# A change to a kernel

A Trainium2 kernel in raw Bass. Each change is traced through the code before it is run; then its result is given, and at the end why.

## The inputs

The reference program's inputs, by name, type and shape:

~~~text
x: float32 [128, 64, 256]
cond_2048: float32 [128, 512]
itok_S_0_1023: int32 [64]
mask_BxS_ik0: int32 [128, 64]
L0_cond_norm_scale: float32 [256]
L0_cond_norm_bias: float32 [256]
L0_cond_Wq: float32 [256, 256]
L0_cond_bq: float32 [256]
L0_cond_Wk: float32 [256, 256]
L0_cond_bk: float32 [256]
L0_cond_Wv: float32 [256, 256]
L0_cond_bv: float32 [256]
L0_cond_film_emb_W: float32 [512, 512]
L0_cond_film_emb_b: float32 [512]
L0_cond_film_norm_scale: float32 [256]
L0_cond_film_norm_bias: float32 [256]
L0_cond_film_out_W: float32 [256, 256]
L0_cond_film_out_b: float32 [256]
L1_cond_W_ada: float32 [512, 768]
L1_cond_b_ada: float32 [768]
L1_cond_gamma: float32 [256]
L1_cond_beta: float32 [256]
L1_cond_W_in: float32 [256, 1024]
L1_cond_conv_w: float32 [512, 1, 4]
L1_cond_conv_b: float32 [512]
L1_cond_W_xp: float32 [512, 96]
L1_cond_W_dt: float32 [64, 512]
L1_cond_b_dt: float32 [512]
L1_cond_A_log: float32 [512, 16]
L1_cond_D_param: float32 [512]
L1_cond_W_out: float32 [512, 256]
~~~

## The kernel

This version passes the check below. Parts that the changes do not touch are left out, as marked.

~~~python
from contextlib import ExitStack
import concourse.bass as bass
from concourse import mybir
ALU = mybir.AluOpType
ACT = mybir.ActivationFunctionType
AX = mybir.AxisListType
F32 = mybir.dt.float32
I32 = mybir.dt.int32
P = 128
BATCH, STEPS, D = 128, 64, 256
COND = 512
HEADS = 16
DH = D // HEADS
FB = D // P
TILES = BATCH * STEPS // P
SEQS = P // STEPS
DI, DS, DTR, TAPS = 512, 16, 64, 4
CB = DI // P
KC = COND // P
T = 4
CHUNKS = STEPS // T
TOK = T * P
ITEMS = DS * T
GROUP = 4
HALF = T // 2
BLOCK = GROUP * HALF
BLOCKS = ITEMS // BLOCK
HTOK = HALF * P
DECAY_BANKS = 4
ON_SCALAR = (1, 3, 5, 16, 26, 36, 45, 47, 49, 51, 53, 55, 57, 59, 61, 63)
RING = 8
LAG = 5
EPS = 1e-5
XRING = 10
AHEAD = 2
MRING = 4
STAGES = 8
FIN = 8
def build(nc, x, cond, itok, mask, norm_scale, norm_bias, Wq, bq, Wk, bk, Wv, bv,
# ... lines 40 to 43 left out
    resid = nc.dram_tensor("resid", (BATCH * STEPS, D), F32, kind="Internal").ap()
    normed = nc.dram_tensor("normed", (BATCH * STEPS, D), F32, kind="Internal").ap()
    ssm_out = nc.dram_tensor("ssm_out", (BATCH, STEPS, D), F32, kind="Internal").ap()
    resid_seq = resid.rearrange("(b t) f -> b t f", t=STEPS)
    normed_seq = normed.rearrange("(b t) f -> b t f", t=STEPS)
    with ExitStack() as ctx:
        def sem(name):
            return ctx.enter_context(nc.semaphore(name))
        def sb(name, shape, stack=ctx, dt=F32):
            return stack.enter_context(nc.sbuf_tensor(name, shape, dt))
        ident = sb("ident", [P, P])
# ... lines 55 to 59 left out
        eye_sum = sb("eye_sum", [P, 2 * DS])
        w_out = sb("w_out", [P, CB, D])
        d_diag = sb("d_diag", [P, CB, P])
# ... lines 63 to 65 left out
        conv_bias, dt_bias, d_col = (col[:, 4 * i:4 * i + 4] for i in range(3))
        ns_col, nb_col, bk_col, fns_col, fnb_col = (col[:, 12 + 2 * i:14 + 2 * i] for i in range(5))
        fb_col = col[:, 22:26]
        mod_scale = sb("mod_scale", [P, D])
        mod_shift = sb("mod_shift", [P, D])
# ... lines 71 to 119 left out
        x1 = sb("x1", [P, 2, D], attn_mem)
# ... lines 121 to 123 left out
        xg = sb("xg", [P, T, D], ssm_mem)
# ... lines 125 to 134 left out
        bc = sb("bc", [P, 2, T, 2 * DS], ssm_mem)
        tap = sb("tap", [P, TOK], ssm_mem)
        bcT = sb("bcT", [P, TOK], ssm_mem)
        decay = sb("decay", [P, 2, GROUP, CB, HTOK], ssm_mem)
        scaled = sb("scaled", [P, RING, DI], ssm_mem)
# ... lines 140 to 147 left out
        bank = [ctx.enter_context(nc.psum_tensor(f"bank{i}", [P, 512], F32)) for i in range(8)]
# ... lines 149 to 154 left out
        s_cols = sem("columns_loaded")
        s_attn_w = sem("attention_weights_loaded")
        s_cond = sem("conditioning_loaded")
        s_ssm_w = sem("mamba_weights_loaded")
        s_pool = sem("pool_constants")
# ... lines 160 to 163 left out
        s_step = sem("vector_setup_steps")
# ... lines 165 to 170 left out
        S = {n: sem(n) for n in names}
        s_x1_out = [sem(f"x1_stored{i}") for i in range(2)]
        s_xh_out = [sem(f"xh_stored{i}") for i in range(2)]
        block = ctx.enter_context(nc.Block())
        def apart(eng):
            eng.sem_inc(s_apart, 1)
        def later(eng, s, tile, need=1):
            eng.wait_ge(s, tile + need)
        def reuse(eng, s, tile, slots):
            if tile >= slots:
                eng.wait_ge(s, tile + (1 - slots))
        def attention_iterations(eng, iteration):
            for j in range(TILES + STAGES - 1):
                iteration(j, [s for s in range(STAGES) if 0 <= j - s < TILES])
        s_xg = sem("rows_gathered")
        s_side_filled = sem("side_filled")
        s_side_moved = [sem(f"side_moved{i}") for i in range(2)]
        s_modulated = sem("modulated")
        s_carried = sem("conv_carry_copied")
        s_tapmul = sem("conv_tap_products_gpsimd")
        s_tapadd = sem("conv_taps_added_gpsimd")
        s_tap0 = sem("conv_first_tap")
        s_xs, s_zs = sem("xs_ready"), sem("zs_ready")
        s_softexp, s_dt = sem("softplus_steps"), sem("dt_ready")
        s_dtxT = sem("dt_times_x")
# ... lines 196 to 206 left out
        s_prep = sem("mamba_constants")
# ... lines 208 to 218 left out
        def at(start, *slots):
            return tuple(start + s for s in slots)
        SLOTS = {"dtr": at(B1, 13, 14), "out1": at(B3, 9, 10, 11), "dt0": at(B1, 18), "z0": at(B1, 16, 17),
# ... lines 222 to 226 left out
        POOL_TAPS = [(m, k) for m in range(CB) for k in range(TAPS - 1)]
        POOL_TAP_SLOTS = at(46, *range(2 * len(POOL_TAPS)))
        SILU = B1 + 9
        MOVE_AFTER = {"dtr": 2, "bcT": 2}
        X_COPY = tuple(SLOTS[f"x{t}"][0] + 1 for t in range(T))
        MODULATE, CARRY, LN = at(0, 14, 18), B1 + 9, B1 + 36
        SOFTPLUS = at(B1, *range(39, 39 + 2 * CB))
        ROWS = {"out1": B3 + 12, "out0": B3 + 0}
        BODIES = range(CHUNKS + 1)
        FIRST = [(0, "h0"), (0, "h1"), (0, "u0"), (0, "u1"), (0, "u2"), (0, "u3"), (1, "h0"), (1, "h1"), (1, "u0"),
                 (1, "u1"), (0, "z0"), (0, "z1"), (0, "dtr"), (0, "dt0"), (1, "u2"), (0, "dt1"), (1, "u3"), (0, "dt2"),
                 (0, "bcT"), (0, "dt3"), (0, "bc"), (0, "z2"), (0, "z3"), (0, "x0"), (0, "x1")]
        FIRST_SIDES = [(k, job) for k, job in FIRST if job[0] != "z"]
        BY_VECTOR = [(k, job) for k, job in FIRST if (k, job) in ((1, "u2"), (1, "u3")) or job[0] == "z"]
        def chunk_at(c, i, position):
            k = c + 2 - position // ITEMS
            return k if position % ITEMS == i and 0 <= k < CHUNKS else None
        SEQUENCE = {(job, k): n for n, (k, job) in enumerate(FIRST_SIDES)}
        COMPLETED = {(job, k): n for n, (k, job) in enumerate(FIRST)}
        for c in BODIES:
            for i in range(ITEMS):
# ... lines 248 to 253 left out
        def side_turn(k, job):
            return SEQUENCE[job, k] % 2, SEQUENCE[job, k] // 2
        def side_of(k, job):
            if job[0] == "z" and k == 0:
                return dec_bank[int(job[1])]
            return side_bank[side_turn(k, job)[0]]
        def filled(eng, k, job):
            eng.wait_ge(s_side_filled, COMPLETED[job, k] + 1)
        def moved(eng, k, job):
            b, turn = side_turn(k, job)
            eng.wait_ge(s_side_moved[b], turn + 1)
        def side_free(eng, k, job):
            b, turn = side_turn(k, job)
            if turn > 0:
                eng.wait_ge(s_side_moved[b], turn)
        def reached(eng, s, value):
            if value > 0:
                eng.wait_ge(s, value)
        def hidden(k):
            return scaled[:, RING - FB:, :] if k == 0 else hT[:, :, :]
        def modulations(k):
            return 0 if k == 0 else 2 * FB + 2 * (k - 1)
        def taps_of(k):
            return POOL_TAPS if k != 1 else [(m, j) for m, j in POOL_TAPS if m >= HALF]
        def taps_to(k):
            return sum(len(taps_of(p)) for p in range(k))
        def taps_added(eng, k):
            eng.wait_ge(s_tapadd, taps_to(k + 1))
            if k == 1:
                eng.wait_ge(s_tap_v, HALF * (TAPS - 1))
        def softplus_steps(k):
            return k * (CB + 1) - (k > 0)
        def scanned(c):
            return 0 <= c < CHUNKS
        def item_of(i):
            block, k = i // BLOCK, i % BLOCK
            return block % (DS // GROUP) * GROUP + k % GROUP, block // (DS // GROUP) * HALF + k // GROUP
        def index_of(n, t):
            return (t // HALF * (DS // GROUP) + n // GROUP) * BLOCK + t % HALF * GROUP + n % GROUP
        def state_of(n, t):
            return fresh[:, n % GROUP, :] if t % HALF == 0 else state[:, n, :]
        def scalings(on_scalar, i):
            return sum((k in ON_SCALAR) == on_scalar for k in range(i))
        def scaled_item(eng, c, i):
            if i < 0:
                c, i = c - 1, i + ITEMS
            if c < 0:
                return
            on_scalar = i in ON_SCALAR
            eng.wait_ge(s_scaled_a if on_scalar else s_scaled_p,
                        c * scalings(on_scalar, ITEMS) + scalings(on_scalar, i) + 1)
        def scaling(eng, c, i):
            n, t = item_of(i)
            if scalings(i in ON_SCALAR, i) == 0:
                moved(eng, c, "bc")
            eng.wait_ge(s_state, c * ITEMS + i + 1)
            reached(eng, s_summed, c * ITEMS + i + 1 - RING)
            return scaled[:, i % RING, :], state_of(n, t), bc[:, c % 2, t, DS + n:DS + n + 1]
        def attention_over(eng):
            for q in range(2):
                eng.wait_ge(s_x1_out[q], 16 * TILES // 2 + 16)
                eng.wait_ge(s_xh_out[q], 16 * TILES // 2 + 16)
        def mamba_sync(sp):
            attention_over(sp)
            sp.wait_ge(s_step, 5)
            def gather(c):
                for t in range(T):
                    row = sp.value_load(order[0:1, bass.ds(c * T + t, 1)], min_val=0, max_val=STEPS - 1)
                    sp.dma_start(xg[:, t:t + 1, :], normed_seq[:, bass.ds(row, 1), :]).then_inc(s_xg, 16)
            gather(0)
            for k in range(2):
                filled(sp, k, "h1")
                apart(sp)
                gather(k + 1)
            def store_rows(c, q):
                sp.wait_ge(s_yo, c * 2 + q + 1)
                apart(sp)
                sp.dma_start(ssm_out[:, bass.ds(c * T + 2 * q, 2), :], yo[:, q, :, :]).then_inc(s_y_out[q], 16)
            def prefetch_resid():
                sp.wait_ge(s_state, (CHUNKS - 1) * ITEMS)
                sp.wait_ge(s_summed, (CHUNKS - 1) * ITEMS)
                moved(sp, CHUNKS - 1, "x3")
                for g in range(STEPS // FIN):
                    sp.dma_start(fin_r[:, g * FIN:(g + 1) * FIN, :], resid_seq[:, g * FIN:(g + 1) * FIN, :])\
                        .then_inc(s_fin_r, 16)
# ... lines 339 to 351 left out
        def final_rows(eng, first):
            for q in range(2):
                eng.wait_ge(s_y_out[q], 16 * CHUNKS + 16)
            for g in range(first, STEPS // FIN, 2):
                for t in range(g * FIN, (g + 1) * FIN):
                    row = eng.value_load(order[0:1, t:t + 1], min_val=0, max_val=STEPS - 1)
                    eng.dma_start(fin_y[:, t:t + 1, :], ssm_out[:, bass.ds(row, 1), :]).then_inc(s_fin_y[g], 16)
            for g in range(first, STEPS // FIN, 2):
                eng.wait_ge(s_sum, g + 1)
                eng.dma_start(out[:, g * FIN:(g + 1) * FIN, :], fin_r[:, g * FIN:(g + 1) * FIN, :]).then_inc(s_out, 16)
        def mamba_gpsimd(gp):
            attention_over(gp)
            gp.memset(raw[:, :, 0:(TAPS - 1) * P], 0.0).then_inc(s_carried, 1)
            gp.memset(state[:, :, :], 0.0).then_inc(s_zeroed, 1)
            def modulate(c, step):
                if step == 0:
                    gp.wait_ge(s_xg, (c + 1) * 16 * T)
                    gp.tensor_tensor(xg[:, :, :], xg[:, :, :], mod_scale[:, None, :].to_broadcast([P, T, D]),
                                     ALU.mult).then_inc(s_modulated, 1)
                else:
                    gp.wait_ge(s_modulated, modulations(c) + 1)
                    gp.tensor_tensor(xg[:, :, :], xg[:, :, :], mod_shift[:, None, :].to_broadcast([P, T, D]),
                                     ALU.add).then_inc(s_modulated, 1)
            def scale_state(c, i):
                dst, h, cn = scaling(gp, c, i)
                apart(gp)
                gp.tensor_scalar(dst, h, cn, 1.0, ALU.mult, ALU.mult).then_inc(s_scaled_p, 1)
            def add_tap(k, which, step):
                m, j = POOL_TAPS[which]
                if (m, j) not in taps_of(k):
                    return
                done = taps_to(k) + taps_of(k).index((m, j))
                x = xs[k % 2][:, m, :]
                if step == 0:
# ... lines 386 to 389 left out
                    gp.tensor_scalar(tap[:, :], raw[:, m, j * P:j * P + TOK], taps[:, m, j:j + 1], 1.0,
                                     ALU.mult, ALU.mult).then_inc(s_tapmul, 1)
                else:
                    gp.wait_ge(s_tapmul, done + 1 - len(POOL_TAPS))
                    gp.tensor_tensor(x, x, tap[:, :], ALU.add).then_inc(s_tapadd, 1)
            def softplus_times_x(k, m, step):
                v = dtT[k % 2][:, m, :]
                if step == 0:
                    gp.wait_ge(s_softexp, softplus_steps(k + 1))
                    gp.tensor_tensor(v, v, tmp[:, m, :], ALU.add).then_inc(s_dt, 1)
                else:
                    gp.wait_ge(s_dt, k * CB + m + 1)
                    gp.tensor_tensor(tmp[:, m, :], v, xs[k % 2][:, m, :], ALU.mult).then_inc(s_dtxT, 1)
            def carry(k):
                taps_added(gp, k)
                apart(gp)
                gp.tensor_copy(raw[:, :, 0:(TAPS - 1) * P], raw[:, :, TOK:TOK + (TAPS - 1) * P])\
                    .then_inc(s_carried, 1)
            def slot(c, i):
                if scanned(c) and i not in ON_SCALAR:
                    scale_state(c, i)
                for step, position in enumerate(POOL_TAP_SLOTS):
                    k = chunk_at(c, i, position)
                    if k is not None:
                        add_tap(k, step // 2, step % 2)
                k = chunk_at(c, i, CARRY)
                if k is not None:
                    carry(k)
                for step, position in enumerate(MODULATE):
                    k = chunk_at(c, i, position)
                    if k is not None:
                        modulate(k, step)
                for step, position in enumerate(SOFTPLUS):
                    k = chunk_at(c, i, position)
                    if k is not None:
                        softplus_times_x(k, step // 2, step % 2)
            for step in range(2):
                modulate(1, step)
            for which, (m, j) in enumerate(POOL_TAPS):
                if m == HALF:
                    for step in range(2):
                        add_tap(1, which, step)
            for c in BODIES:
                for i in range(ITEMS):
                    slot(c, i)
        def mamba_tensor(pe):
            attention_over(pe)
            pe.wait_ge(s_prep, 1)
            def turn_decay(c, i):
                n, t = item_of(i)
                pe.wait_ge(s_decay, (c * BLOCKS + i // BLOCK) * GROUP * CB + n % GROUP * CB + CB)
                reached(pe, s_state, c * ITEMS + i + 1 - DECAY_BANKS)
                if c == 0 and i < DECAY_BANKS:
                    pe.wait_ge(s_z0, i + 1)
                for m in range(CB):
                    mm = pe.transpose(dec_bank[i % DECAY_BANKS][:, m * P:(m + 1) * P],
                                      decay[:, i // BLOCK % 2, n % GROUP, m, t % HALF * P:(t % HALF + 1) * P],
                                      ident[:, :])
                mm.then_inc(s_turned, 1)
            def sum_state(c, i):
                n, t = item_of(i)
                scaled_item(pe, c, i)
                for m in range(CB):
                    mm = pe.matmul(y_bank[t % HALF][:, m * P:(m + 1) * P], scaled[:, i % RING, m * P:(m + 1) * P],
                                   ident[:, :], is_transpose=True, start=False, stop=(n == DS - 1),
                                   skip_group_check=True)
                mm.then_inc(s_summed, 1)
            def skip_term(c, t):
                if t == 0:
                    pe.wait_ge(s_xs, c + 1)
                reached(pe, s_gated, c * T + t - HALF + 1)
                for m in range(CB):
                    mm = pe.matmul(y_bank[t % HALF][:, m * P:(m + 1) * P], d_diag[:, m, :],
                                   xs[c % 2][:, m, t * P:(t + 1) * P],
                                   start=(m == 0), stop=False, skip_group_check=True)
                mm.then_inc(s_skip, 1)
            def fill(k, job, piece):
                pieces = len(SLOTS[job])
                side = side_of(k, job)
                if piece == 0 and (job, k) in SEQUENCE:
                    side_free(pe, k, job)
                kind, b = (job[:-1], int(job[-1])) if job[-1].isdigit() else (job, 0)
                x = xs[k % 2]
                if kind == "out":
                    if piece == 0:
                        pe.wait_ge(s_gated, k * T + 2 * b + 2)
                    both = [(q, m) for q in range(2) for m in range(CB)]
                    for q, m in both[piece * 3:piece * 3 + 3]:
                        t = 2 * b + q
                        mm = pe.matmul(side[:, q * D:(q + 1) * D], zs[k % 2][:, m, t * P:(t + 1) * P], w_out[:, m, :],
                                       start=(m == 0), stop=(m == CB - 1))
                elif kind == "z":
                    mm = pe.matmul(side[:, :], w_in[:, piece, DI + b * P:DI + (b + 1) * P], hidden(k)[:, piece, :],
                                   start=(piece == 0), stop=(piece == FB - 1))
                elif kind == "h":
                    pe.wait_ge(s_modulated, FB + b + 1 if k == 0 else modulations(k + 1))
                    for t in range(T):
                        mm = pe.transpose(side[:, t * P:(t + 1) * P], xg[:, t, b * P:(b + 1) * P], ident[:, :])
                elif kind == "u":
                    if piece == 0:
                        moved(pe, k, "h1")
                    mm = pe.matmul(side[:, :], w_in[:, piece, b * P:(b + 1) * P], hidden(k)[:, piece, :],
                                   start=(piece == 0), stop=(piece == FB - 1))
                elif kind == "dtr":
                    pe.wait_ge(s_xs, k + 1)
                    for g in range(P // DTR):
                        m = 2 * piece + g
                        mm = pe.matmul(side[g * DTR:(g + 1) * DTR, :], w_xp[:, m, 0:DTR], x[:, m, :],
                                       start=(piece == 0), stop=(piece == pieces - 1), skip_group_check=True)
                elif kind == "bcT":
                    for g in (2 * piece, 2 * piece + 1):
                        mm = pe.matmul(side[g * 2 * DS:(g + 1) * 2 * DS, :], w_xp[:, g, DTR:DTR + 2 * DS],
                                       x[:, g, :], start=True, stop=True, tile_position=(0, g * 2 * DS))
                elif kind == "bc":
                    if piece == 0:
                        moved(pe, k, "bcT")
                    for t in (2 * piece, 2 * piece + 1):
                        mm = pe.matmul(side[:, t * 2 * DS:(t + 1) * 2 * DS], bcT[:, t * P:(t + 1) * P], eye_sum[:, :],
                                       start=True, stop=True)
                elif kind == "dt":
                    moved(pe, k, "dtr")
                    mm = pe.matmul(side[:, :], w_dt[:, b * P:(b + 1) * P], dtrT[:, :], start=True, stop=True)
                elif kind == "x":
                    pe.wait_ge(s_dtxT, (k + 1) * CB)
                    for m in range(CB):
                        mm = pe.transpose(side[:, m * P:(m + 1) * P], tmp[:, m, b * P:(b + 1) * P], ident[:, :])
                if piece == pieces - 1:
                    mm.then_inc(s_side_filled, 1)
            SKIPS = [index_of(0, t) + LAG - 1 for t in range(T)]
            def slot(c, i):
                if i + 2 < ITEMS:
                    if scanned(c):
                        turn_decay(c, i + 2)
                elif scanned(c + 1):
                    turn_decay(c + 1, i + 2 - ITEMS)
                if scanned(c) and i in SKIPS:
                    skip_term(c, SKIPS.index(i))
                for job in SLOTS:
                    for piece, position in enumerate(SLOTS[job]):
                        k = chunk_at(c, i, position)
                        if k is not None:
                            fill(k, job, piece)
                if i >= LAG and scanned(c):
                    sum_state(c, i - LAG)
                if i < LAG and scanned(c - 1):
                    sum_state(c - 1, i - LAG + ITEMS)
            for k, job in FIRST:
                for piece in range(len(SLOTS[job])):
                    fill(k, job, piece)
                if (k, job) == (0, "x1"):
                    turn_decay(0, 0)
                    turn_decay(0, 1)
            for c in BODIES:
                for i in range(ITEMS):
                    slot(c, i)
        def mamba_scalar(act):
            attention_over(act)
            act.wait_ge(s_ssm_w, 16 * 7)
            def make_decay(c, block, e):
                half, n, m = block // (DS // GROUP), block % (DS // GROUP) * GROUP + e // CB, e % CB
                reached(act, s_turned, c * ITEMS + (block - 2) * BLOCK + GROUP + e // CB + 1)
                if block == 0 and e < CB:
                    act.wait_ge(s_dt, c * CB + m + 1)
                act.activation(decay[:, block % 2, e // CB, m, :], dtT[c % 2][:, m, half * HTOK:(half + 1) * HTOK],
                               ACT.Exp, scale=decay_rate[:, m, n:n + 1]).then_inc(s_decay, 1)
            def move(k, job):
# ... lines 556 to 562 left out
                elif kind == "u":
                    if k == 1:
                        act.wait_ge(s_carry0, b + 1)
                    elif b == 0:
                        act.wait_ge(s_carried, max(k, 1))
                    ins = act.activation(raw[:, b, (TAPS - 1) * P:], side[:, :], ACT.Copy)
                elif kind == "dtr":
# ... lines 570 to 590 left out
            def scale_state(c, i):
                dst, h, cn = scaling(act, c, i)
                act.activation(dst, h, ACT.Copy, scale=cn).then_inc(s_scaled_a, 1)
            flat = tmp[:, :, :].rearrange("p a b -> p (a b)")
            def silu_x(k):
                taps_added(act, k)
                x = xs[k % 2][:, :, :].rearrange("p a b -> p (a b)")
                act.activation(x, x, ACT.Silu).then_inc(s_xs, 1)
            def silu_z(k):
                if k == 0:
                    act.wait_ge(s_z0, CB)
                else:
                    for b in range(CB):
                        moved(act, k, f"z{b}")
                z = zs[k % 2][:, :, :].rearrange("p a b -> p (a b)")
                act.activation(z, z, ACT.Silu).then_inc(s_zs, 1)
            def softplus_log(k):
                act.wait_ge(s_softexp, softplus_steps(k) + CB)
                act.activation(flat, flat, ACT.Ln, bias=1.0).then_inc(s_softexp, 1)
            def slot(c, i):
                for e in (2 * (i % BLOCK), 2 * (i % BLOCK) + 1):
                    if i // BLOCK + 1 < BLOCKS:
                        if scanned(c):
                            make_decay(c, i // BLOCK + 1, e)
                    elif scanned(c + 1):
                        make_decay(c + 1, 0, e)
                if i < 2 and scanned(c - 1) and i - 2 + ITEMS in ON_SCALAR:
                    scale_state(c - 1, i - 2 + ITEMS)
                if i >= 2 and scanned(c) and i - 2 in ON_SCALAR:
                    scale_state(c, i - 2)
                for job in SLOTS:
                    k = chunk_at(c, i, SLOTS[job][-1] + MOVE_AFTER.get(job, 1))
                    if k is not None and job[:3] != "out" and job[0] != "x":
                        move(k, job)
                for start, silu in ((SILU, silu_x), (SILU + B1, silu_z)):
                    k = chunk_at(c, i, start)
                    if k is not None:
                        silu(k)
                k = chunk_at(c, i, LN)
                if k is not None:
                    softplus_log(k)
# ... lines 632 to 642 left out
            act.wait_ge(s_prep_a, 2)
            for e in range(GROUP * CB):
                make_decay(0, 0, e)
            for c in BODIES:
                for i in range(ITEMS):
                    slot(c, i)
            final_rows(act, 1)
        def mamba_vector(ve):
            attention_over(ve)
            ve.wait_ge(s_ssm_w, 16 * 7)
            for m in range(CB):
                ve.tensor_scalar(d_diag[:, m, :], ident[:, :], d_col[:, m:m + 1], 1.0, ALU.mult, ALU.mult)\
                    .then_inc(s_step, 1)
            ve.tensor_reduce(eye_sum[:, :], ident[:, :].rearrange("p (g e) -> p e g", e=2 * DS), AX.X, ALU.add)\
                .then_inc(s_step, 1)
            ve.wait_ge(s_step, 19 + 5)
            ve.sem_inc(s_prep, 1)
            def keep_state(c, i):
                n, t = item_of(i)
                h = state[:, n, :] if t % HALF == 0 else fresh[:, n % GROUP, :]
                ve.wait_ge(s_turned, c * ITEMS + i + 1)
                reached(ve, s_state, c * ITEMS + i + 1 - GROUP)
                ve.tensor_tensor(dec_bank[i % DECAY_BANKS][:, :], dec_bank[i % DECAY_BANKS][:, :], h, ALU.mult)\
                    .then_inc(s_kept, 1)
            def feed_state(c, i):
                n, t = item_of(i)
                if n == 0:
                    moved(ve, c, f"x{t}")
                ve.wait_ge(s_kept, c * ITEMS + i + 1)
                scaled_item(ve, c, i - (BLOCK if t % HALF == 0 else ITEMS // 2))
                ve.scalar_tensor_tensor(state_of(n, t), dtx[c % 2][:, t, :], bc[:, c % 2, t, n:n + 1],
                                        dec_bank[i % DECAY_BANKS][:, :], ALU.mult, ALU.add).then_inc(s_state, 1)
            def gate(c, t):
                if t == 0:
                    ve.wait_ge(s_zs, c + 1)
                ve.wait_ge(s_summed, c * ITEMS + index_of(DS - 1, t) + 1)
                z = zs[c % 2][:, :, t * P:(t + 1) * P]
                ve.tensor_tensor(z, y_bank[t % HALF][:, :].rearrange("p (a b) -> p a b", b=P), z, ALU.mult)\
                    .then_inc(s_gated, 1)
            def rows(k, job):
                q = int(job[-1])
                filled(ve, k, job)
                ve.wait_ge(s_y_out[q], k * 16 + 16)
                ve.tensor_tensor(yo[:, q, :, :], side_of(k, job)[:, :].rearrange("p (a b) -> p a b", b=D),
                                 mod_gate[:, None, :].to_broadcast([P, 2, D]), ALU.mult)\
                    .then_inc(s_side_moved[side_turn(k, job)[0]], 1)
                moved(ve, k, job)
                ve.sem_inc(s_yo, 1)
            def copy_x(k, t):
                filled(ve, k, f"x{t}")
                ve.tensor_copy(dtx[k % 2][:, t, :], side_of(k, f"x{t}")[:, :])\
                    .then_inc(s_side_moved[side_turn(k, f"x{t}")[0]], 1)
# ... lines 695 to 717 left out
            def first_modulation():
                blocks = [xg[:, :, b * P:(b + 1) * P] for b in range(FB)]
                ve.wait_ge(s_xg, 16 * T)
                for b, g in enumerate(blocks):
                    ve.tensor_tensor(g, g, mod_scale[:, None, b * P:(b + 1) * P].to_broadcast([P, T, P]), ALU.mult)\
                        .then_inc(s_modulated, 1)
                for b, g in enumerate(blocks):
                    ve.wait_ge(s_modulated, b + 1)
                    ve.tensor_tensor(g, g, mod_shift[:, None, b * P:(b + 1) * P].to_broadcast([P, T, P]), ALU.add)\
                        .then_inc(s_modulated, 1)
            def first_taps(k, m, s_added):
                x = xs[k][:, m, :]
                ve.wait_ge(s_tap0, k * CB + m + 1)
                for j in range(TAPS - 1):
                    done = m * (TAPS - 1) + j
                    reached(ve, s_added, done)
                    ve.scalar_tensor_tensor(x, raw[:, m, j * P:j * P + TOK], taps[:, m, j:j + 1], x, ALU.mult, ALU.add)\
                        .then_inc(s_added, 1)
            def first_carry(m):
                ve.wait_ge(s_tapadd, (m + 1) * (TAPS - 1))
                ve.tensor_copy(raw[:, m, 0:(TAPS - 1) * P], raw[:, m, TOK:TOK + (TAPS - 1) * P]).then_inc(s_carry0, 1)
            def first_move(k, job):
                b, side = int(job[1]), side_of(k, job)
                filled(ve, k, job)
                if job[0] == "z":
                    ve.tensor_copy(zs[k][:, b, :], side[:, :]).then_inc(s_z0, 1)
                else:
                    ve.wait_ge(s_carry0, b + 1)
                    ve.tensor_copy(raw[:, b, (TAPS - 1) * P:], side[:, :])\
                        .then_inc(s_side_moved[side_turn(k, job)[0]], 1)
                    moved(ve, k, job)
                    ve.tensor_scalar(xs[k][:, b, :], raw[:, b, (TAPS - 1) * P:], taps[:, b, TAPS - 1:TAPS],
                                     conv_bias[:, b:b + 1], ALU.mult, ALU.add).then_inc(s_tap0, 1)
            def first_softplus():
                for m in range(CB):
                    v = dtT[0][:, m, :]
                    ve.wait_ge(s_log0, m + 1)
                    ve.tensor_tensor(v, v, tmp[:, m, :], ALU.add).then_inc(s_dt, 1)
                for m in range(CB):
                    ve.wait_ge(s_dt, m + 1)
                    ve.tensor_tensor(tmp[:, m, :], dtT[0][:, m, :], xs[0][:, m, :], ALU.mult).then_inc(s_dtxT, 1)
            first_modulation()
            for m in range(CB):
# ... lines 761 to 783 left out
        def _(sp):
            with nc.allow_non_contiguous_dma(reason="short per-feature vectors"):
                for dst, src in ((ns_col, norm_scale), (nb_col, norm_bias), (bk_col, bk),
                                 (fns_col, film_norm_scale), (fnb_col, film_norm_bias), (fb_col, film_b),
                                 (conv_bias, conv_b), (dt_bias, b_dt), (d_col, D_param)):
                    sp.dma_start(dst, src.rearrange("(c p) -> p c", p=P)).then_inc(s_cols, 16)
            sp.dma_start(cond_s[:, :], cond).then_inc(s_cond, 16)
            sp.dma_start(film_w[:, :, :], film_W.rearrange("(c p) n -> p c n", p=P)).then_inc(s_cond, 16)
            sp.dma_start(ada_w[:, :, :], W_ada.rearrange("(c p) n -> p c n", p=P)).then_inc(s_cond, 16)
            sp.dma_start(b_mod[:, :], b_ada.rearrange("(a n) -> a n", a=1)).then_inc(s_cond, 16)
            sp.dma_start(gamma_bc[:, :], gamma.rearrange("(a n) -> a n", a=1).to_broadcast([P, D])).then_inc(s_cond, 16)
            sp.dma_start(beta_bc[:, :], beta.rearrange("(a n) -> a n", a=1).to_broadcast([P, D])).then_inc(s_cond, 16)
            sp.dma_start(mask_i[:, :], mask_flat.rearrange("(k p) -> k p", p=P)).then_inc(s_cond, 16)
            sp.dma_start(order_i[:, :], itok.rearrange("(a n) -> a n", a=1)).then_inc(s_cond, 16)
# ... lines 798 to 800 left out
            for dst, src in ((b_qv[:, 0:D], bq), (b_qv[:, D:2 * D], bv), (b_fo[:, :], film_out_b)):
                sp.dma_start(dst, src.rearrange("(a n) -> a n", a=1).to_broadcast([P, D])).then_inc(s_attn_w, 16)
            def load(k):
                reuse(sp, S["x1_ready"], k, XRING)
                apart(sp)
                sp.dma_start(xt[:, k % XRING, :], x_tok[k * P:(k + 1) * P, :]).then_inc(s_x[k % XRING], 16)
                reuse(sp, S["mneg_ready"], k, MRING)
                apart(sp)
                sp.dma_start(mask_bc[:, k % MRING, :],
                             mask_flat[k * P:(k + 1) * P].rearrange("(a n) -> a n", a=1).to_broadcast([P, P]))\
                    .then_inc(s_mk[k % MRING], 16)
            def iteration(j, stages):
                for k in (range(AHEAD + 1) if j == 0 else [j + AHEAD]):
                    if k < TILES:
                        load(k)
                if 7 in stages:
                    k = j - 7
                    later(sp, S["xh_ready"], k)
                    apart(sp)
                    sp.dma_start(normed[k * P:(k + 1) * P, :], xh[:, k % 2, :]).then_inc(s_xh_out[k % 2], 16)
                if 6 in stages:
                    k = j - 6
                    later(sp, S["x1_ready"], k)
                    apart(sp)
                    sp.dma_start(resid[k * P:(k + 1) * P, :], x1[:, k % 2, :]).then_inc(s_x1_out[k % 2], 16)
                if j == 3:
                    for dst, src in ((w_in[:, :, :], W_in), (w_xp[:, :, :], W_xp), (w_out[:, :, :], W_out)):
                        sp.dma_start(dst, src.rearrange("(c p) n -> p c n", p=P)).then_inc(s_ssm_w, 16)
                    for g in range(P // DTR):
                        sp.dma_start(w_dt[g * DTR:(g + 1) * DTR, :], W_dt).then_inc(s_ssm_w, 16)
                    sp.dma_start(decay_rate[:, :, :], A_log.rearrange("(c p) n -> p c n", p=P)).then_inc(s_ssm_w, 16)
                    sp.dma_start(taps[:, :, :], conv_w.rearrange("(c p) o k -> p c (o k)", p=P)).then_inc(s_ssm_w, 16)
            attention_iterations(sp, iteration)
# ... lines 834 to 850 left out
            def normalise(dst, src, norm, slot, done):
                gp.tensor_scalar(dst, src, mv[:, norm, slot, 0:1], rstd[:, norm, slot, 0:1],
                                 ALU.subtract, ALU.mult).then_inc(S[done], 1)
            def iteration(j, stages):
                done = [n for n, stage in enumerate((1, 5, 7)) if stage in stages]
                if done:
                    p, n = (j - 1) % 2, slice(done[0], done[-1] + 1)
                    for norm in done:
                        later(gp, S[("x_meanvar", "y_meanvar", "x1_meanvar")[norm]], j - (1, 5, 7)[norm])
                    apart(gp)
                    gp.tensor_scalar(rstd[:, n, p, 1:2], mv[:, n, p, 1:2], EPS, None, ALU.add).then_inc(S["var_plus"], 1)
                    later(gp, S["var_plus"], j - 1)
                    gp.tensor_tensor(rstd[:, n, p, 0:1], rstd[:, n, p, 1:2],
                                     half_pow[:, None, :].to_broadcast([P, len(done), 1]), ALU.pow)\
                        .then_inc(S["rstd_ready"], 1)
                    later(gp, S["rstd_ready"], j - 1)
                if 3 in stages:
                    k = j - 3
                    kk = kT[:, k % 2, :, :]
                    later(gp, S["k_rec"], k)
                    gp.tensor_tensor(kk, kk, krec[:, :, None].to_broadcast([P, FB * SEQS, STEPS]), ALU.mult)\
                        .then_inc(S["k_normed"], 1)
                if 1 in stages:
                    k = j - 1
                    reuse(gp, S["xT_ready"], k, 1)
                    apart(gp)
                    normalise(xn[:, :], xt[:, k % XRING, :], 0, k % 2, "x_norm")
                if 5 in stages:
                    k = j - 5
                    reuse(gp, S["ynT_ready"], k, 1)
                    apart(gp)
                    normalise(yn[:, :], yt[:, :], 1, k % 2, "y_norm")
                if 7 in stages:
                    k = j - 7
                    gp.wait_ge(s_xh_out[k % 2], 16 * (k // 2) + 16)
                    apart(gp)
                    normalise(xh[:, k % 2, :], x1[:, k % 2, :], 2, k % 2, "xh_ready")
                if 0 in stages:
                    gp.wait_ge(s_mk[j % MRING], 16 * (j // MRING) + 16)
                    reuse(gp, S["k_biased"], j, MRING)
                    apart(gp)
                    gp.tensor_scalar(mneg[:, j % MRING, :], mask_bc[:, j % MRING, :], 1.0, -1e30,
                                     ALU.is_equal, ALU.mult).then_inc(S["mneg_ready"], 1)
                if 2 in stages:
                    k = j - 2
                    x = xt[:, k % XRING, :]
                    later(gp, S["x_norm"], k)
                    gp.tensor_tensor(x, x, b_fo[:, :], ALU.add).then_inc(S["x_biased"], 1)
# ... lines 899 to 901 left out
        def _(pe):
            pe.wait_ge(s_pool, 7)
            pe.wait_ge(s_ve, 1)
            for c in range(KC):
                mm = pe.transpose(bank[0][:, c * P:(c + 1) * P], cond_s[:, c * P:(c + 1) * P], ident[:, :])
            mm.then_inc(s_pe, 1)
            pe.wait_ge(s_ve, 2)
            pe.transpose(bank[1][:, 0:TILES], mask_f[:, :], ident[0:STEPS, 0:STEPS]).then_inc(s_pe, 1)
            pe.wait_ge(s_ae, 2)
            for m in range(4):
# ... lines 912 to 923 left out
            def heads_product(k, q):
                rows = slice(q * STEPS, (q + 1) * STEPS)
                for h in range(FB):
                    mm = pe.matmul(b_at[:, (q * FB + h) * P:(q * FB + h + 1) * P], vt[rows, k % 4, h * P:(h + 1) * P],
                                   kq[rows, k % 2, h * P:(h + 1) * P], start=True, stop=True)
                return mm
# ... lines 930 to 1007 left out
            def iteration(j, stages):
                if 2 in stages:
                    k = j - 2
                    later(act, S["k_shifted"], k)
                    kk = kT[:, k % 2, :, :].rearrange("p a b -> p (a b)")
                    act.activation(kk, kk, ACT.Exp).then_inc(S["k_exp"], 1)
                if 3 in stages:
                    k = j - 3
                    later(act, S["kq_turned"], k)
                    reuse(act, S["y_ready"], k, 2)
                    act.activation(kq[:, k % 2, :], b_kq[:, :], ACT.Copy).then_inc(S["kq_ready"], 1)
                if 2 in stages:
                    k = j - 2
                    later(act, S["q_shifted"], k)
                    act.activation(qe[:, k % 2, :], qe[:, k % 2, :], ACT.Exp).then_inc(S["q_exp"], 1)
                    later(act, S["qv_biased"], k)
                    reuse(act, S["at_ready"], k, 4)
                    act.activation(vt[:, k % 4, :], qv[:, D:2 * D], ACT.Copy, scale=keep[:, k:k + 1])\
                        .then_inc(S["v_ready"], 1)
                if 1 in stages:
                    k = j - 1
                    later(act, S["xT_ready"], k)
                    reuse(act, S["qv_ready"], k, 2)
                    for c in range(FB):
                        ins = act.activation(xnT[:, k % 2, c, :], b_xT[:, c * P:(c + 1) * P], ACT.Identity,
                                             scale=ns_col[:, c:c + 1], bias=nb_col[:, c:c + 1])
                    ins.then_inc(S["xnT_ready"], 1)
                if 5 in stages:
                    k = j - 5
                    later(act, S["ynT_ready"], k)
                    reuse(act, S["film_act"], k, 1)
                    for c in range(FB):
                        for q in range(SEQS):
                            a, b = c * P + q * STEPS, k * SEQS + q
                            ins = act.activation(fu[:, a:a + STEPS], b_ynT[:, a:a + STEPS], ACT.Identity,
                                                 scale=film_s[:, c, b:b + 1], bias=film_t[:, c, b:b + 1])
                    ins.then_inc(S["film_in"], 1)
                    later(act, S["film_in"], k)
                    act.activation(fth[:, :], fu[:, :], ACT.Tanh, scale=0.5).then_inc(S["film_tanh"], 1)
# ... lines 1047 to 1050 left out
        def _(ve):
# ... lines 1052 to 1055 left out
            ve.scalar_tensor_tensor(cond_t[:, :], cond_t[:, :], 1.0, cond_s[:, :], ALU.add, ALU.mult)\
                .then_inc(s_step, 1)
            ve.wait_ge(s_step, 1)
            ve.tensor_scalar(cond_s[:, :], cond_t[:, :], 0.5, None, ALU.mult).then_inc(s_ve, 1)
            ve.tensor_scalar(mask_f[:, :], mask_i[:, :], 1.0, None, ALU.not_equal).then_inc(s_ve, 1)
            ve.tensor_copy(order_f[:, 0, :], order_i[:, :]).then_inc(s_step, 1)
            ve.wait_ge(s_step, 2)
            ve.tensor_scalar(order_f[:, 1, :], order_f[:, 0, :], 0.0, float(STEPS), ALU.is_lt, ALU.mult)\
                .then_inc(s_step, 1)
            ve.wait_ge(s_step, 3)
            ve.tensor_tensor(order_f[:, 0, :], order_f[:, 0, :], order_f[:, 1, :], ALU.add).then_inc(s_step, 1)
            ve.wait_ge(s_step, 4)
            ve.tensor_scalar(order[:, :], order_f[:, 0, :], 0.0, float(STEPS - 1), ALU.max, ALU.min)\
                .then_inc(s_step, 1)
            ve.wait_ge(s_pe, 2)
            ve.tensor_copy(keep[:, :], bank[1][:, 0:TILES]).then_inc(s_step, 1)
            ve.wait_ge(s_pe, 3)
            ve.wait_ge(s_cols, 16 * 9)
            for c in range(FB):
                ve.tensor_scalar(film_s[:, c, :], bank[2][:, c * P:(c + 1) * P], fb_col[:, c:c + 1], 1.0,
                                 ALU.add, ALU.add).then_inc(s_step, 1)
                ve.tensor_scalar(film_t[:, c, :], bank[2][:, (2 + c) * P:(3 + c) * P], fb_col[:, 2 + c:3 + c], None,
                                 ALU.add).then_inc(s_step, 1)
            ve.wait_ge(s_step, 10)
            for c in range(FB):
                ve.scalar_tensor_tensor(film_t[:, c, :], film_s[:, c, :], fnb_col[:, c:c + 1], film_t[:, c, :],
                                        ALU.mult, ALU.add).then_inc(s_step, 1)
            ve.wait_ge(s_step, 12)
            for c in range(FB):
                ve.tensor_scalar(film_s[:, c, :], film_s[:, c, :], fns_col[:, c:c + 1], None, ALU.mult)\
                    .then_inc(s_step, 1)
            ve.wait_ge(s_pe, 4)
            ve.scalar_tensor_tensor(mod_scale[:, :], bank[3][:, D:2 * D], 1.0, gamma_bc[:, :], ALU.add, ALU.mult)\
                .then_inc(s_step, 1)
            ve.scalar_tensor_tensor(mod_shift[:, :], bank[3][:, D:2 * D], 1.0, beta_bc[:, :], ALU.add, ALU.mult)\
                .then_inc(s_step, 1)
            ve.tensor_copy(mod_gate[:, :], bank[4][:, 0:D]).then_inc(s_step, 1)
            ve.wait_ge(s_step, 17)
            ve.tensor_tensor(mod_shift[:, :], bank[3][:, 0:D], mod_shift[:, :], ALU.add).then_inc(s_step, 1)
            ve.wait_ge(s_attn_w, 16 * 7)
            ve.tensor_scalar(w_fo[:, :, :], w_fo[:, :, :], 0.5, None, ALU.mult).then_inc(s_step, 1)
            ve.wait_ge(s_step, 19)
            ve.wait_ge(s_pool, 7)
            ve.sem_inc(s_const, 1)
            def row_stats(src, norm, k, stats_done, meanvar_done):
                reuse(ve, S[meanvar_done], k, 2)
                ve.bn_stats(stats[:, norm, k % 2, :], src).then_inc(S[stats_done], 1)
            def row_meanvar(norm, k, stats_done, used, meanvar_done):
                later(ve, S[stats_done], k)
                reuse(ve, S[used], k, 2)
                apart(ve)
                ve.bn_aggr(mv[:, norm, k % 2, :], stats[:, norm, k % 2, :]).then_inc(S[meanvar_done], 1)
            def by_head(ap):
                return ap.rearrange("p (h e) -> p h e", e=DH)
            def iteration(j, stages):
# ... lines 1111 to 1113 left out
                if 3 in stages:
                    later(ve, S["q_exp"], k3)
                    reuse(ve, S["q_rec"], k3, 1)
                    ve.tensor_reduce(qsum[:, :], by_head(qe[:, k3 % 2, :]), AX.X, ALU.add).then_inc(S["q_sum"], 1)
                    later(ve, S["k_exp"], k3)
                    reuse(ve, S["k_rec"], k3, 1)
                    ve.tensor_reduce(ksum[:, :], kT[:, k3 % 2, :, :], AX.X, ALU.add).then_inc(S["k_sum"], 1)
                    later(ve, S["q_sum"], k3)
                    ve.reciprocal(qrec[:, k3 % 4, :], qsum[:, :]).then_inc(S["q_rec"], 1)
# ... lines 1123 to 1143 left out
                if 2 in stages:
                    later(ve, S["k_biased"], k2)
                    ve.tensor_reduce(kmax[:, :], kk, AX.X, ALU.max).then_inc(S["k_max"], 1)
                if 0 in stages:
                    row_meanvar(0, j, "x_stats", "x_norm", "x_meanvar")
                if 6 in stages:
                    later(ve, S["film_tanh"], k6)
                    reuse(ve, S["proj_ready"], k6, 1)
                    ve.scalar_tensor_tensor(fs[:, :, :].rearrange("p a b -> p (a b)"), fth[:, :], 1.0, fu[:, :],
                                            ALU.add, ALU.mult).then_inc(S["film_act"], 1)
                if 2 in stages:
                    later(ve, S["qv_ready"], k2)
                    reuse(ve, S["v_ready"], k2, 1)
                    ve.tensor_tensor(qv[:, :], b_qvp[:, :], b_qv[:, :], ALU.add).then_inc(S["qv_biased"], 1)
                if 2 in stages:
                    later(ve, S["k_max"], k2)
                    ve.tensor_tensor(kk, kk, kmax[:, :, None].to_broadcast([P, FB * SEQS, STEPS]), ALU.subtract)\
                        .then_inc(S["k_shifted"], 1)
                    later(ve, S["qv_biased"], k2)
                    ve.tensor_reduce(qmax[:, :], q, AX.X, ALU.max).then_inc(S["q_max"], 1)
                if 4 in stages:
                    later(ve, S["y_ready"], k4)
# ... lines 1166 to 1192 left out
_INS = ['x', 'cond_2048', 'itok_S_0_1023', 'mask_BxS_ik0', 'L0_cond_norm_scale', 'L0_cond_norm_bias',
# ... lines 1194 to 1198 left out
_OUTS = [((BATCH, STEPS, D), 'float32')]
def kernel(**inputs):
# ... lines 1201 to 1206 left out
    for name in _INS:
        a = _np.ascontiguousarray(inputs[name])
        arrays[f"in_{name}_dram"] = a
        args.append(nc.dram_tensor(f"in_{name}_dram", a.shape, _mybir.dt.from_np(a.dtype), kind="ExternalInput").ap())
    for i, (shape, dtype) in enumerate(_OUTS):
        dt = _mybir.dt.from_np(_np.dtype(dtype))
        args.append(nc.dram_tensor(f"out_{i}_dram", shape, dt, kind="ExternalOutput").ap())
# ... lines 1214 to 1218 left out
~~~

## The check

Each version is built for the chip and then run in the instruction-level simulator with its race detector on. The run must end, and the outputs must be finite and agree with the reference within bounds. A version can fail by a data race, a semaphore race, a deadlock, NaN or inf, wrong values, a read of memory that it has not written, or a refusal by the build. The simulator fills memory that was never written with NaN and refuses most reads of bytes that still belong to an earlier tile.

## Change 1, to the kernel above

~~~diff
--- before.py
+++ after.py
@@ -183,6 +183,7 @@
             for j in range(TILES + STAGES - 1):
                 iteration(j, [s for s in range(STAGES) if 0 <= j - s < TILES])
         s_xg = sem("rows_gathered")
+        s_xg1 = sem("second_chunk_rows_gathered")
         s_side_filled = sem("side_filled")
         s_side_moved = [sem(f"side_moved{i}") for i in range(2)]
         s_modulated = sem("modulated")
@@ -234,8 +235,8 @@
         ROWS = {"out1": B3 + 12, "out0": B3 + 0}
         BODIES = range(CHUNKS + 1)
         FIRST = [(0, "h0"), (0, "h1"), (0, "u0"), (0, "u1"), (0, "u2"), (0, "u3"), (1, "h0"), (1, "h1"), (1, "u0"),
-                 (1, "u1"), (0, "z0"), (0, "z1"), (0, "dtr"), (0, "dt0"), (1, "u2"), (0, "dt1"), (1, "u3"), (0, "dt2"),
-                 (0, "bcT"), (0, "dt3"), (0, "bc"), (0, "z2"), (0, "z3"), (0, "x0"), (0, "x1")]
+                 (1, "u1"), (0, "z0"), (0, "z1"), (0, "dtr"), (0, "dt0"), (0, "dt1"), (1, "u2"), (0, "dt2"), (0, "bcT"),
+                 (0, "dt3"), (1, "u3"), (0, "bc"), (0, "z2"), (0, "z3"), (0, "x0"), (0, "x1")]
         FIRST_SIDES = [(k, job) for k, job in FIRST if job[0] != "z"]
         BY_VECTOR = [(k, job) for k, job in FIRST if (k, job) in ((1, "u2"), (1, "u3")) or job[0] == "z"]
         def chunk_at(c, i, position):
@@ -269,6 +270,9 @@
         def reached(eng, s, value):
             if value > 0:
                 eng.wait_ge(s, value)
+        def gathered(k):
+            two = scaled[:, 0:2, :].rearrange("p a (b f) -> p (a b) f", f=D)
+            return two if k == 1 else xg[:, :, :]
         def hidden(k):
             return scaled[:, RING - FB:, :] if k == 0 else hT[:, :, :]
         def modulations(k):
@@ -319,12 +323,12 @@
             def gather(c):
                 for t in range(T):
                     row = sp.value_load(order[0:1, bass.ds(c * T + t, 1)], min_val=0, max_val=STEPS - 1)
-                    sp.dma_start(xg[:, t:t + 1, :], normed_seq[:, bass.ds(row, 1), :]).then_inc(s_xg, 16)
+                    sp.dma_start(gathered(c)[:, t:t + 1, :], normed_seq[:, bass.ds(row, 1), :]).then_inc(s_xg1 if c == 1 else s_xg, 16)
             gather(0)
-            for k in range(2):
-                filled(sp, k, "h1")
-                apart(sp)
-                gather(k + 1)
+            gather(1)
+            filled(sp, 0, "h1")
+            apart(sp)
+            gather(2)
             def store_rows(c, q):
                 sp.wait_ge(s_yo, c * 2 + q + 1)
                 apart(sp)
@@ -365,12 +369,12 @@
             gp.memset(state[:, :, :], 0.0).then_inc(s_zeroed, 1)
             def modulate(c, step):
                 if step == 0:
-                    gp.wait_ge(s_xg, (c + 1) * 16 * T)
-                    gp.tensor_tensor(xg[:, :, :], xg[:, :, :], mod_scale[:, None, :].to_broadcast([P, T, D]),
+                    gp.wait_ge(s_xg1 if c == 1 else s_xg, max(c, 1) * 16 * T)
+                    gp.tensor_tensor(gathered(c), gathered(c), mod_scale[:, None, :].to_broadcast([P, T, D]),
                                      ALU.mult).then_inc(s_modulated, 1)
                 else:
                     gp.wait_ge(s_modulated, modulations(c) + 1)
-                    gp.tensor_tensor(xg[:, :, :], xg[:, :, :], mod_shift[:, None, :].to_broadcast([P, T, D]),
+                    gp.tensor_tensor(gathered(c), gathered(c), mod_shift[:, None, :].to_broadcast([P, T, D]),
                                      ALU.add).then_inc(s_modulated, 1)
             def scale_state(c, i):
                 dst, h, cn = scaling(gp, c, i)
@@ -423,6 +427,7 @@
                     k = chunk_at(c, i, position)
                     if k is not None:
                         softplus_times_x(k, step // 2, step % 2)
+            gp.wait_ge(s_modulated, modulations(1))
             for step in range(2):
                 modulate(1, step)
             for which, (m, j) in enumerate(POOL_TAPS):
@@ -434,7 +439,8 @@
                     slot(c, i)
         def mamba_tensor(pe):
             attention_over(pe)
-            pe.wait_ge(s_prep, 1)
+            pe.wait_ge(s_ssm_w, 16 * 7)
+            pe.wait_ge(s_prep, CB + 1)
             def turn_decay(c, i):
                 n, t = item_of(i)
                 pe.wait_ge(s_decay, (c * BLOCKS + i // BLOCK) * GROUP * CB + n % GROUP * CB + CB)
@@ -484,7 +490,7 @@
                 elif kind == "h":
                     pe.wait_ge(s_modulated, FB + b + 1 if k == 0 else modulations(k + 1))
                     for t in range(T):
-                        mm = pe.transpose(side[:, t * P:(t + 1) * P], xg[:, t, b * P:(b + 1) * P], ident[:, :])
+                        mm = pe.transpose(side[:, t * P:(t + 1) * P], gathered(k)[:, t, b * P:(b + 1) * P], ident[:, :])
                 elif kind == "u":
                     if piece == 0:
                         moved(pe, k, "h1")
@@ -534,11 +540,10 @@
                 if i < LAG and scanned(c - 1):
                     sum_state(c - 1, i - LAG + ITEMS)
             for k, job in FIRST:
+                if k == 0 and job in ("x0", "x1"):
+                    turn_decay(0, int(job[1]))
                 for piece in range(len(SLOTS[job])):
                     fill(k, job, piece)
-                if (k, job) == (0, "x1"):
-                    turn_decay(0, 0)
-                    turn_decay(0, 1)
             for c in BODIES:
                 for i in range(ITEMS):
                     slot(c, i)
@@ -649,14 +654,6 @@
             final_rows(act, 1)
         def mamba_vector(ve):
             attention_over(ve)
-            ve.wait_ge(s_ssm_w, 16 * 7)
-            for m in range(CB):
-                ve.tensor_scalar(d_diag[:, m, :], ident[:, :], d_col[:, m:m + 1], 1.0, ALU.mult, ALU.mult)\
-                    .then_inc(s_step, 1)
-            ve.tensor_reduce(eye_sum[:, :], ident[:, :].rearrange("p (g e) -> p e g", e=2 * DS), AX.X, ALU.add)\
-                .then_inc(s_step, 1)
-            ve.wait_ge(s_step, 19 + 5)
-            ve.sem_inc(s_prep, 1)
             def keep_state(c, i):
                 n, t = item_of(i)
                 h = state[:, n, :] if t % HALF == 0 else fresh[:, n % GROUP, :]
@@ -1069,8 +1066,14 @@
                 .then_inc(s_step, 1)
             ve.wait_ge(s_pe, 2)
             ve.tensor_copy(keep[:, :], bank[1][:, 0:TILES]).then_inc(s_step, 1)
+            ve.wait_ge(s_pool, 7)
+            ve.wait_ge(s_cols, 16 * 9)
+            for m in range(CB):
+                ve.tensor_scalar(d_diag[:, m, :], ident[:, :], d_col[:, m:m + 1], 1.0, ALU.mult, ALU.mult)\
+                    .then_inc(s_prep, 1)
+            ve.tensor_reduce(eye_sum[:, :], ident[:, :].rearrange("p (g e) -> p e g", e=2 * DS), AX.X, ALU.add)\
+                .then_inc(s_prep, 1)
             ve.wait_ge(s_pe, 3)
-            ve.wait_ge(s_cols, 16 * 9)
             for c in range(FB):
                 ve.tensor_scalar(film_s[:, c, :], bank[2][:, c * P:(c + 1) * P], fb_col[:, c:c + 1], 1.0,
                                  ALU.add, ALU.add).then_inc(s_step, 1)
@@ -1095,7 +1098,6 @@
             ve.wait_ge(s_attn_w, 16 * 7)
             ve.tensor_scalar(w_fo[:, :, :], w_fo[:, :, :], 0.5, None, ALU.mult).then_inc(s_step, 1)
             ve.wait_ge(s_step, 19)
-            ve.wait_ge(s_pool, 7)
             ve.sem_inc(s_const, 1)
             def row_stats(src, norm, k, stats_done, meanvar_done):
                 reuse(ve, S[meanvar_done], k, 2)
~~~

### Trace

**Step 1. Diff inventory.**
- New semaphore `s_xg1`.
- `FIRST` is reordered: dt1 moves before (1,u2), and (1,u3) moves after dt3. This touches the `SEQUENCE` and `COMPLETED` numbers, hence side banks and turns.
- New `gathered(k)`: chunk 1 rows live in `scaled[:, 0:2, :]`, all others in `xg`.
- Sync: gather(1) follows gather(0) at once, and gather(2) follows `filled(sp, 0, "h1")`.
- GpSimd `modulate`: new tile and semaphore, plus a wait for `s_modulated` at `modulations(1)`.
- Tensor: waits on `s_ssm_w` 112 and `s_prep` 5. The "h" transposes read `gathered(k)`. `turn_decay(0,0)` now precedes x0 and `turn_decay(0,1)` precedes x1.
- Vector: `d_diag` and `eye_sum` are made in setup and count on `s_prep`. The `s_pool` and `s_cols` waits move up. The `s_ssm_w` and `s_step` 24 waits go.

**Step 2. Shape and legality of the new tile.** `scaled` is [P, 8, 512]. Slots 0:2 hold 1024 floats, and T*D = 4*256 = 1024. In "p a (b f) -> p (a b) f" the strides are 512 for a and 256 for b with b = 2, so they merge into stride 256, count 4. The operand is SBUF fp32 starting at partition 0, which suits GpSimd, the PE and a DMA alike.

**Step 3. Can gather(1) hit memory still used by attention?** `scaled` is in `ssm_mem`. `mamba_sync` begins with `attention_over(sp)`, which waits for both parities of the x1 and xh stores. The xh store of tile 63 depends on the normalise, its statistics and everything before them. gather(0) writes `xg` in the same memory class after the same waits. The row index comes from `order`, covered by `sp.wait_ge(s_step, 5)`.

**Step 4. Does anything else use `scaled[:, 0:2]` early?** `hidden(0)` uses `scaled[:, 6:8]`, which is disjoint. The first scaling writes are item 0 (GpSimd, slot 0) and item 1 (ScalarE, slot 1). Each engine's first scaling waits `moved(eng, c, "bc")`. The bc fill follows (1,h1) in PE order, and the Trainium skill's tensor engine page says matmuls complete in program order, so the chunk 1 transposes have finished reading. Item 0 also needs `s_state` 1, hence x0. For slots 6 and 7, the readers z2 and z3 still precede x0 in `FIRST`, and item 6 waits for state 7.

**Step 5. Counts on `s_xg` and `s_xg1`.** gather(0) brings `s_xg` to 64, gather(2) to 128 and gather(3) to 192. `modulate(2)` waits max(2,1)*64 = 128, and `modulate(3)` waits 192. The last, k = 15, waits 960. `modulate(1)` waits 64 on `s_xg1`, whose only four DMAs are gather(1)'s. `first_modulation` waits `s_xg` 64. Could gather(2) fill that count? It is issued only after (0,h1) is filled, which needs `s_modulated` 4 and so comes after that wait. Later gather calls sit in left-out lines of `mamba_sync` and are not guessed at.

**Step 6. Is `xg` free for gather(2)?** Its chunk 0 users are the vector modulation and the PE transposes h0 and h1. `filled(sp, 0, "h1")` waits `s_side_filled` 2, after both transposes. `modulate(1)` no longer touches `xg`.

**Step 7. `s_modulated`.** The vector makes 1 to 4. The vector waits for 1 and 2, and the PE for 3 and 4. Could GpSimd's increments stand in for these, now that `modulate(1)` no longer follows a gather ordered behind h1? `gp.wait_ge(s_modulated, modulations(1))` holds it at 4. GpSimd then makes 5, waits `modulations(1)+1` = 5, and makes 6. The PE's (1,h0) waits `modulations(2)` = 6. `modulate(2)` runs in slot (0,14), after item 0's scaling, which waits for work after (1,h1). Its step 1 waits 7, and PE h for chunk 2 waits 8. The counts agree.

**Step 8. Side banks under the new order.** `FIRST_SIDES` from index 10: dtr, dt0, dt1, 1u2, dt2, bcT, dt3, 1u3, bc, x0, x1, still 21 entries in all, so later parities do not shift. Waits by `side_free`:
- dt1 (12, bank 0) waits for dtr moved.
- 1u2 (13, bank 1) waits for dt0.
- dt2 (14) waits for dt1.
- bcT (15) waits for 1u2, moved by the vector.
- dt3 (16) waits for dt2.
- 1u3 (17) waits for bcT.
- bc (18) waits for dt3, turn 9.
- x0 (19) waits for 1u3, turn 9.
- x1 (20) waits for bc.

The bc fill also waits for bcT moved, bank 1 value 8.

**Step 9. Does that close a cycle?** Within ScalarE's own jobs (dtr, dt0, dt1, dt2, bcT, dt3, bc) the relative order is unchanged. Within the vector's (z0, z1, 1u2, 1u3, z2, z3) it is too. The vector's 1u3 now needs dt2 and bcT moved, neither of which needs `first_softplus` on printed lines. Formerly bcT's bank 0 turn waited for 1u3, so the vector had to move 1u3 before the log of m = 3, and it still can. The interleavings in `mamba_scalar`, `mamba_vector` and `move` are partly left out, which leaves a remainder unseen.

**Step 10. `s_tap0` ordering.** ScalarE's 1u1 work precedes its dt0 move, and the vector's 1u2 fill waits for dt0 moved. So the vector's count for (1,u2) still comes after ScalarE's for (1,u1). The exact ScalarE increment line is left out.

**Step 11. Earlier `turn_decay`.** `turn_decay(0,0)` waits `s_decay` 4 and `s_z0` 1; `turn_decay(0,1)` waits `s_decay` 8 and `s_z0` 2. Decay needs `s_dt`, which the vector's softplus makes before x0's `s_dtxT` 4. ScalarE's `silu_z(0)` needs `s_z0` 4, and z2 and z3 are already issued. No decay input waits for x0. dec_bank[0] was copied out under `s_z0` 1 and dec_bank[1] under `s_z0` 2, so a PE write cannot meet that vector read.

**Step 12. Moved constants.** `d_diag` and `eye_sum` are allocated with the default stack, outside `ssm_mem`, so attention does not reuse them. `ident` is read after `s_pool` 7 and `d_col` after `s_cols` 144. The vector had already waited `s_pe` 2, and the PE itself began with `s_pool` 7, so the `s_pool` wait cannot block. `s_step` after keep is 6 and after film 10, matching `wait_ge(s_step, 10)`; later values 12, 17 and 19 hold because the five new ops count on `s_prep`, CB+1 = 5.

**Step 13. Waits that left with the removed block.** Who now orders `taps` for the vector? `first_taps` waits `s_tap0`, raised for chunk 0 after ScalarE's own `s_ssm_w` 112. (1,u2) follows `filled` from the PE, which now waits 112 (3 + 2 + 2 loads = 7). The PE reads `w_in`, `w_xp`, `w_dt` and `w_out` under that same wait. The PE's attention ordering is its own `attention_over`. `s_const` still follows the pool wait in vector order. Any unseen waiter on `s_step` 24 is not assumed.

**Step 14. Weighing.** No fault is found on the printed lines. The riskiest new access is the chunk 1 gather and in-place modulation in `scaled[:, 0:2]` beside the first scaling writes, closed by `moved(eng, c, "bc")`. The second is the early GpSimd increment, closed by the new `s_modulated` wait. The remaining risk is a cycle through the unseen mover order. The forecast is that the version should pass.

Verdict before the run: it passes the check (chance of passing: 84 in 100).

### Result

The version passed the check. It also gave the right result on a Trainium2 chip.

## Why change 1 passed

A near version failed with a semaphore race:

~~~text
SemaphoreRace: DVE (I-36298) waits for semaphore $176 rows_gathered >= 64, which can be met by SP (I-855) (incremented it to 16), SP (I-869) (incremented it to 32), SP (I-883) (incremented it to 48), SP (I-897) (incremented it to 64) and also by SP (I-883) (incremented it to 48), SP (I-897) (incremented it to 64), SP (I-911) (incremented it to 80), SP (I-925) (incremented it to 96): on hardware the wait may pass after either.
~~~

From that version to this one:

~~~diff
--- before.py
+++ after.py
@@ -184,4 +184,5 @@
                 iteration(j, [s for s in range(STAGES) if 0 <= j - s < TILES])
         s_xg = sem("rows_gathered")
+        s_xg1 = sem("second_chunk_rows_gathered")
         s_side_filled = sem("side_filled")
         s_side_moved = [sem(f"side_moved{i}") for i in range(2)]
@@ -323,5 +324,5 @@
                 for t in range(T):
                     row = sp.value_load(order[0:1, bass.ds(c * T + t, 1)], min_val=0, max_val=STEPS - 1)
-                    sp.dma_start(gathered(c)[:, t:t + 1, :], normed_seq[:, bass.ds(row, 1), :]).then_inc(s_xg, 16)
+                    sp.dma_start(gathered(c)[:, t:t + 1, :], normed_seq[:, bass.ds(row, 1), :]).then_inc(s_xg1 if c == 1 else s_xg, 16)
             gather(0)
             gather(1)
@@ -369,5 +370,5 @@
             def modulate(c, step):
                 if step == 0:
-                    gp.wait_ge(s_xg, (c + 1) * 16 * T)
+                    gp.wait_ge(s_xg1 if c == 1 else s_xg, max(c, 1) * 16 * T)
                     gp.tensor_tensor(gathered(c), gathered(c), mod_scale[:, None, :].to_broadcast([P, T, D]),
                                      ALU.mult).then_inc(s_modulated, 1)
~~~

The most fragile place is that `gather(1)` now follows `gather(0)` with no wait between them, so eight row DMAs can be in flight together. Before the change, `filled(sp, k, "h1")` stood in front of `gather(1)` and `gather(2)`, and (0,h1) could only fill after the vector's `ve.wait_ge(s_xg, 16 * T)` had passed.

The near version counted both gathers on `rows_gathered`. Its message says the vector's wait for 64 can be met by I-855, I-869, I-883 and I-897, or by I-883, I-897, I-911 and I-925. I-911 and I-925 are evidently the first DMAs of `gather(1)`. The wait could then pass before chunk 0's first rows had landed in `xg`. The Trainium skill's DMA page gives the hardware rule: completion is not FIFO, and when DMAs in flight share a semaphore, a later one's early completions can fill the count that an earlier one's wait expects.

`.then_inc(s_xg1 if c == 1 else s_xg, 16)` removes this. Only `gather(0)` can supply `s_xg` 64, because `gather(2)` still stands behind `filled(sp, 0, "h1")`. `modulate(1)` waits for 64 on `s_xg1`, which has four increments of 16. `max(c, 1) * 16 * T` makes chunk 2 wait for 128 on `s_xg` and chunk 15 for 960, the sum of fifteen gathers.

The added `gp.wait_ge(s_modulated, modulations(1))` keeps GpSimd's increments away from the counts 1 to 4. A version without that wait was not run.

The trace in hindsight. The forecast was right. Step 5 decided it: it separated the two counts and showed that `gather(2)` comes only after the vector's wait for 64. It did not spell out that `gather(1)` on `s_xg` could have met that wait. Steps 9 and 10 leaned on partly left-out mover code, as did step 13 for who raises `s_tap0`; the later gather calls in step 5 were also unseen. The simulator's pass settles the doubt about a mover cycle and a waiter on `s_step` 24 for the built program. On the chip, the correct result is the evidence of one reported run.

To carry over. When a wait between two groups of DMAs is removed, check whether the later group's increments can meet the earlier group's wait on a shared semaphore. If the groups get separate semaphores, recount every later threshold on both.
